# A change to a kernel

A Trainium2 kernel in raw Bass. Each change is traced through the code before it is run; then its result is given, and at the end why.

## The inputs

The reference program's inputs, by name, type and shape:

~~~text
x: float32 [100000, 32]
src: int32 [25000]
dst: int32 [25000]
edge_attr_16: float32 [25000, 16]
edge_weight: float32 [25000]
L0_gnn_kernel: float32 [16, 1024]
L0_gnn_bias: float32 [1024]
L1_gnn_W1: float32 [64, 32]
L1_gnn_b1: float32 [32]
L1_gnn_gamma1: float32 [32]
L1_gnn_beta1: float32 [32]
L1_gnn_W2: float32 [32, 32]
L1_gnn_b2: float32 [32]
L1_gnn_gamma2: float32 [32]
L1_gnn_beta2: float32 [32]
L3_gnn_beta: float32 [1]
L3_gnn_W1: float32 [32, 64]
L3_gnn_b1: float32 [64]
L3_gnn_W2: float32 [64, 32]
L3_gnn_b2: float32 [32]
~~~

## The kernel

This version passes the check below. Parts that the changes do not touch are left out, as marked.

~~~python
import concourse.bass as bass
from concourse import mybir
from contextlib import ExitStack
# ... lines 4 to 9 stand in the diff
P = 128
D = 32
BOND = 16
# ... lines 13 to 18 left out
def gnn(nc, x, src, dst, attr, weight, bond_k, bond_b, w1a, b1a, g1a, be1a, w1b, b1b, g1b, be1b,
        beta3, w3a, b3a, w3b, b3b, out):
    NODES = x.shape[0]
    EDGES = src.shape[0]
    TILES = -(-EDGES // (P * 4)) * 4
    SLOTS = P * TILES
    QUADS = TILES // 4
    FULL_P = EDGES // TILES
    REST = EDGES - FULL_P * TILES
    assert FULL_P == P - 1 and 0 < REST < TILES
    SORT_C = 256
# ... lines 30 to 34 left out
    W_AT, DST_AT, X_AT = BOND, BOND + 1, BOND + 2
    ROW = X_AT + D
    XROW = D + 1
    LOS = -(-NODES // P)
    LO_H = LOS // 2
    LAST_N = LOS * P
    XROWS = 71
    XCH = (NODES // P) // XROWS
    assert XCH * XROWS == NODES // P
    XLEFT = NODES - P * XCH * XROWS
# ... lines 45 to 51 stand in the diff
    ctx = ExitStack()
    with ctx:
        def sb(name, shape, dt=FP32):
            return ctx.enter_context(nc.sbuf_tensor(name, shape, dt))
        def pb(name, shape, dt=FP32):
            return ctx.enter_context(nc.psum_tensor(name, shape, dt))
        def sem(name):
            return ctx.enter_context(nc.semaphore(name))
        def dram(name, shape, dt=FP32):
            return nc.dram_tensor(name, shape, dt, kind="Internal").ap()
# ... lines 62 to 64 left out
        nodes_x = dram("nodes_x", (NODES, XROW))
        x1_table, x2_table, y1_table = (dram(n, (SLOTS, D)) for n in ("x1_table", "x2_table", "y1_table"))
        y2_table, y3_table = (dram(n, (SLOTS, D)) for n in ("y2_table", "y3_table"))
        h_table = dram("h_table", (SLOTS, D))
        rows = sb("rows", [P, TILES, ROW])
        x_src = rows[:, :, X_AT:ROW]
        x_dst_rows = sb("x_dst_rows", [P, TILES, XROW])
        x_dst = x_dst_rows[:, :, 0:D]
        buf_ab = sb("buf_ab", [P, 2, TILES + 2, D])
        wide_a, wide_b, wide_c = buf_ab[:, 0], buf_ab[:, 1], sb("wide_c", [P, TILES + 2, D])
        buf_a, buf_b, buf_c = (w[:, 0:TILES, :] for w in (wide_a, wide_b, wide_c))
        x_state = rows[:, :, :].rearrange("p t r -> p (t r)")[:, 0:TILES * D].rearrange("p (t d) -> p t d", d=D)
        spare = x_dst_rows[:, :, :].rearrange("p t k -> p (t k)")
# ... lines 78 to 84 left out
        early2 = x_dst_rows[:, :, :].rearrange("p t k -> p (t k)")
        cnt, tot, run, turned_last = (early2[:, n * 896:n * 896 + w] for n, w in
                                      enumerate((LOS, LOS, LOS, 7 * P)))
        ones_wide = early2[:, 4 * 896:4 * 896 + LOS]
        attr_in = rows[:, :, :].rearrange("p t r -> p (t r)")[:, 0:TILES * BOND].rearrange(
            "p (t k) -> p t k", k=BOND)
# ... lines 91 to 109 left out
        dst_index = sb("dst_index", [P, TILES], I32)
# ... lines 111 to 147 left out
        mean = sb("mean", [P, TILES])
        var = sb("var", [P, TILES])
        eps_c = sb("eps_c", [P, 1])
# ... lines 151 to 158 stand in the diff
        b1_row = sb("b1_row", [1, P])
        b2_row = sb("b2_row", [1, P])
        bn_par = sb("bn_par", [P, 4, D])
        beta_c = sb("beta_c", [P, 1])
        w3a_bd = sb("w3a_bd", [P, P])
        w3b_bd = sb("w3b_bd", [P, H2])
# ... lines 165 to 168 left out
        idle_row = sb("idle_row", [P, D])
        sums = sb("sums", [P, 2, D])
        bn_mean = sb("bn_mean", [P, D])
# ... lines 172 to 183 stand in the diff
        moves, key_turned = 0, []
        for level in range(1, ID_BITS + 1):
# ... lines 186 to 188 left out
                key_turned += [key_pair[moves % 2], key_pair[(moves + 1 + crossing) % 2]]
                moves += 2
# ... lines 191 to 201 stand in the diff
        for t in range(2):
            r = slice(H2 * t, H2 * t + H2)
            weight_loads += [(w3b_bd[r, D * t:D * t + D], w3b), (b3a_c[r, :], b3a.unsqueeze(1))]
        iotas = sem("iotas")
        ident_made = sem("ident_made")
# ... lines 207 to 210 left out
        packed_done = sem("packed_done")
        rows_stored = sem("rows_stored")
# ... lines 213 to 219 stand in the diff
        sorted_stored = sem("sorted_stored")
        keys_back = sem("keys_back")
# ... lines 222 to 232 left out
        last_known = sem("last_known")
        got_dst = [sem(f"got_dst{c}") for c in range(NC)]
# ... lines 235 to 240 stand in the diff
        h_stored = sem("h_stored")
        count_known = sem("count_known")
# ... lines 243 to 254 left out
        root_ready = sem("root_ready")
        rooted = sem("rooted")
# ... lines 257 to 263 stand in the diff
        hid_done = sem("hid_done")
        exp_ready = sem("exp_ready")
        exp_done = sem("exp_done")
        x_loaded = [sem(f"x_loaded{n}") for n in range(2)]
        x_added = sem("x_added")
        x_stored = [sem(f"x_stored{n}") for n in range(2)]
# ... lines 270 to 277 stand in the diff
                    if q < QUADS:
                        first(q, q % 2)
                    if q:
                        second(q - 1, (q - 1) % 2)
                return
            with eng.Fori(0, LOOPS) as i:
                for j in range(LOOP + 1):
                    if j < LOOP:
                        first(i * LOOP + j, j % 2)
                    if j:
                        second(i * LOOP + j - 1, (j - 1) % 2)
            first(QUADS - 1, (QUADS - 1) % 2)
            second(QUADS - 1, (QUADS - 1) % 2)
# ... lines 291 to 296 left out
        def quad(buf, q):
            return buf[:, bass.ds(q * 4, 4), :].rearrange("p t d -> p (t d)")
        def slots_norm(of, to, sq):
            return [(of[:, a:b], to[:, a:b], sq[:, a:b], mean[:, a:b], var[:, a:b]) for a, b in CHUNKS]
# ... lines 301 to 307 stand in the diff
        def _(sp):
            def by_edge(to, of):
                full = FULL_P * TILES
                yield sp.dma_start(to[0:FULL_P, 0:TILES], of[0:full].rearrange("(p t) k -> p t k", t=TILES))
                yield sp.dma_start(to[FULL_P:P, 0:REST], of[full:EDGES].unsqueeze(0))
            sp.wait_ge(keys_blank, 1)
            for to in (src_raw, key_i):
                for load in by_edge(to[:, :].unsqueeze(2), src.unsqueeze(1)):
                    load.then_inc(src_in, 16)
            sp.wait_ge(edges_blank, 1)
            for to, of in ((attr_in, attr), (key_prev[:, :].unsqueeze(2), weight.unsqueeze(1)),
                           (dst_index[:, :].unsqueeze(2), dst.unsqueeze(1))):
# ... lines 320 to 322 left out
            sp.dma_start(sorted_keys[0:1].unsqueeze(0), zero1[:, :]).then_inc(sorted_stored, 16)
# ... lines 324 to 340 left out
            sp.dma_start(last_left[:, :], node_last[full:NODES].unsqueeze(1)).then_inc(last_back, 16)
# ... lines 342 to 344 left out
            def by_slot(table):
                return table.rearrange("(p t) d -> p t d", p=P)
            sp.wait_ge(zeros_made, 1)
            for table in (y2_table, y3_table):
                for n in range(4):
                    sp.dma_start(table.rearrange("(p t) d -> p (t d)", p=P)[:, n * ZEROS:(n + 1) * ZEROS],
                                 x_ring[0][:, 0:ZEROS]).then_inc(zeros_stored, 16)
# ... lines 352 to 358 stand in the diff
                sp.dma_start(buf_b, by_slot(h_table)).then_inc(h_back, 16)
                sp.wait_ge(state_made, 2)
                sp.dma_start(by_slot(x2_table), x_state).then_inc(state_stored, 16)
                sp.wait_ge(h_put, 16 * vw * 2)
                sp.dma_start(buf_a, by_slot(h_table)).then_inc(h_back, 16)
                sp.wait_ge(state_made, 3)
                sp.dma_start(by_slot(y1_table), buf_c).then_inc(state_stored, 16)
                sp.wait_ge(y_put, 16 * (vw + 2) * 2)
                sp.wait_ge(h_put, 16 * vw * 3)
                sp.dma_start(buf_a, by_slot(h_table)).then_inc(h_back, 16)
                sp.dma_start(buf_c, by_slot(y3_table)).then_inc(y3_back, 16)
                sp.wait_ge(y3_back, 16)
                sp.wait_ge(state_stored, 16 * 3)
            narrow_or_wide(sp, layers)
        @block.scalar
        def _(act):
            act.wait_ge(blocks_blank, 1)
            for to, of in weight_loads:
# ... lines 377 to 379 left out
            def load(c):
                if c >= 2:
                    act.wait_ge(x_stored[c % 2], 16 * (c // 2))
                act.dma_start(x_ring[c % 2][:, :], x_rows(x, c)).then_inc(x_loaded[c % 2], 16)
            def pad(c, ring, tail, padded, to):
# ... lines 385 to 387 left out
                act.activation(padded[:, :, D], tail, ACT.Copy).then_inc(x_padded, 1)
                act.activation(padded[:, :, 0:D], ring, ACT.Copy).then_inc(x_padded, 1)
# ... lines 390 to 392 left out
            padded_rows = nodes_x[0:full].rearrange("(p c r) k -> c p r k", c=XCH, r=XROWS)
            left = x_ring[XCH % 2][0:XLEFT, 0:D]
            load(0)
            act.wait_ge(last_back, 32)
            for c in range(XCH):
                if c + 1 < XCH:
                    load(c + 1)
                pad(c, x_ring[c % 2][:, :].rearrange("p (r d) -> p r d", d=D),
                    last_sb[:, c * XROWS:(c + 1) * XROWS], x_pad[c % 2], padded_rows[c])
                act.wait_ge(x_added, c + 1)
                act.dma_start(x_rows(out, c), x_ring[c % 2][:, :]).then_inc(x_stored[c % 2], 16)
            act.wait_ge(x_stored[XCH % 2], 16 * (XCH // 2))
            act.dma_start(left, x[full:NODES, :]).then_inc(x_loaded[XCH % 2], 16)
            pad(XCH, left.unsqueeze(1), last_left[:, :], x_pad[XCH % 2][0:XLEFT, 0:1],
                nodes_x[full:NODES].unsqueeze(1))
# ... lines 408 to 410 left out
            def square(part):
                act.wait_ge(centred, normed[0] + part + 1)
                of = act_parts[part]
                act.activation(of[2], of[1], ACT.Square).then_inc(squared, 1)
            def root(part):
                act.wait_ge(root_ready, normed[0] + part + 1)
                v = act_parts[part][4]
                act.activation(v, v, ACT.Sqrt, bias=eps_c[:, :], scale=1.0 / D).then_inc(rooted, 1)
            def norm(parts):
                act_parts[:] = parts
                for n in range(len(parts) + 1):
                    if n < len(parts):
                        square(n)
                    if n:
                        root(n - 1)
                normed[0] += len(parts)
            act_parts = []
            def edge_norm():
                for n, (a, b) in enumerate(CHUNKS):
                    act.wait_ge(centred, normed[0] + n + 1)
                    act.activation(buf_b[:, a:b], buf_c[:, a:b], ACT.Square).then_inc(squared, 1)
                act.wait_ge(root_ready, normed[0] + NC)
                act.activation(bn_scale[:, :], bn_scale[:, :], ACT.Sqrt, bias=eps_c[:, :], scale=1.0 / EDGES)\
                    .then_inc(rooted, NC)
                normed[0] += NC
            def copy_turned(stage, blocks):
                def copy(q, s):
                    act.wait_ge(turned, stage * QUADS + q + 1)
                    act.wait_ge(lin_mm, stage * QUADS + q + 1)
                    act.activation(w_t[s][:, 0:blocks, :], ps_t[s][:, 0:blocks, :], ACT.Copy)\
                        .then_inc(copied, 1)
                return copy
            def take(stage):
                def move(q, s):
                    act.wait_ge(lin_mm, stage * QUADS + q + 3)
                    act.activation(quad(buf_c, q), ps_o[s][:, 0, :], ACT.Copy).then_inc(lin_used, 1)
                return move
            def hidden(q, s):
                act.wait_ge(hid_mm, q + 1)
                act.wait_ge(lin_mm, 3 * QUADS + q + 1)
                act.activation(r_t[s][:, :, :], ps_u[s][:, :, 0:P], ACT.Relu, bias=b3a_c[:, :])\
                    .then_inc(hid_done, 1)
            for n in range(2):
                act.wait_ge(x_stored[n], 16 * ((XCH + 2 - n) // 2))
# ... lines 455 to 472 stand in the diff
                norm(live_norm(vw))
                first_then_second(act, copy_turned(1, 2), take(1))
                edge_norm()
                first_then_second(act, copy_turned(2, 1), take(2))
# ... lines 477 to 480 left out
                act.activation(buf_b, buf_b, ACT.Exp).then_inc(exp_done, 1)
                first_then_second(act, copy_turned(3, 1), hidden)
                normed[0] = NC
            narrow_or_wide(act, layers)
        @block.gpsimd
        def _(gp):
            gp.iota(edge_id[:, 0:TILES], pattern=[[1, TILES]], base=0, channel_multiplier=TILES)\
                .then_inc(iotas, 1)
            gp.iota(edge_id[:, TILES:SORT_C], pattern=[[1, SORT_C - TILES]], base=SLOTS,
                    channel_multiplier=SORT_C - TILES).then_inc(iotas, 1)
            gp.iota(slot_id[:, :], pattern=[[1, TILES]], base=0, channel_multiplier=TILES).then_inc(iotas, 1)
            gp.iota(lo_iota[:, :], pattern=[[1, LOS]], base=0, channel_multiplier=0,
                    allow_small_or_imprecise_dtypes=True).then_inc(iotas, 1)
            gp.iota(col_i[:, :], pattern=[[1, SORT_C]], base=0, channel_multiplier=0).then_inc(iotas, 1)
            gp.iota(part_i[:, :], pattern=[[1, 1]], base=0, channel_multiplier=1).then_inc(iotas, 1)
# ... lines 496 to 502 stand in the diff
                             pattern=[[-1, P]], channel_multiplier=1).then_inc(ident_made, 1)
            gp.affine_select(out=ones_full[:, :], in_=ones_full[:, :], compare_op=ALU.is_gt, fill=0.0,
                             base=FULL_P, pattern=[[0, P]], channel_multiplier=-1).then_inc(ident_made, 1)
            def gather(to, table, index, t, signal):
                gp.indirect_dma_start(out=to, out_offset=None, in_=table,
                                      in_offset=bass.IndirectOffsetOnAxis(ap=index[:, t:t + 1], axis=0),
                                      bounds_check=table.shape[0] - 1,
                                      oob_is_err=False).then_inc(signal, 16)
            def scatter(table, index, of, t, signal):
                gp.indirect_dma_start(out=table, in_=of, in_offset=None,
                                      out_offset=bass.IndirectOffsetOnAxis(ap=index[:, t:t + 1], axis=0),
                                      bounds_check=table.shape[0] - 1, oob_is_err=False).then_inc(signal, 16)
            gp.wait_ge(edges_blank, 1)
            gp.wait_ge(src_in, 16 * 4)
            for t in range(TILES):
                gather(packed[:, t, X_AT:ROW], x, src_raw, t, got_xs)
            gp.wait_ge(rows_stored, 16)
            gp.wait_ge(src_known, 1)
            for t in range(TILES):
                gather(rows[:, t, :], edge_rows, row_index, t, got_rows)
            gp.wait_ge(dst_known, 1)
# ... lines 524 to 530 stand in the diff
            gp.wait_ge(count_known, 1)
            def layers(vw):
                gathers, puts_h, puts_y = [0], [0], [0]
                def at_live(buf, table):
                    for j in range(1, 1 + vw):
                        gather(buf[:, j, :], table, live_last, j, got_live)
                def put_h():
                    puts_h[0] += 1
                    gp.wait_ge(h_made, puts_h[0])
                    for j in range(1, 1 + vw):
                        scatter(h_table, live_slot, wide_b[:, j, :], j, h_put)
                    gp.wait_ge(h_put, 16 * vw * puts_h[0])
                def put_y(table):
                    puts_y[0] += 1
                    gp.wait_ge(y_made, puts_y[0])
                    for j in range(vw + 2):
                        scatter(table, live_y, wide_b[:, j, :], j, y_put)
                    gp.wait_ge(y_put, 16 * (vw + 2) * puts_y[0])
                gp.wait_ge(last_listed, 1)
                at_live(x_live, x1_table)
                gp.wait_ge(slot_listed, 1)
                put_h()
                gp.wait_ge(state_stored, 16 * 2)
                at_live(x_live, x2_table)
                put_h()
                gp.wait_ge(state_stored, 16 * 3)
                at_live(wide_b, y1_table)
                gp.wait_ge(y_listed, 1)
                put_y(y2_table)
                at_live(wide_b, y2_table)
                put_y(y3_table)
                at_live(wide_b, y3_table)
                put_h()
                for n in range(2):
                    gp.wait_ge(x_stored[n], 16 * ((XCH + 2 - n) // 2))
                for t in range(TILES):
                    if t % 4 == 0:
                        gp.wait_ge(lin_used, 3 * QUADS + t // 4 + 3)
                    scatter(out, tail_index, x_state[:, t, :], t, out_rows)
                gp.wait_ge(out_rows, 16 * TILES)
            narrow_or_wide(gp, layers)
        @block.vector
        def _(v):
            steps = [0]
            def step(ins):
                steps[0] += 1
                ins.then_inc(dve_step, 1)
            def settle():
                v.wait_ge(dve_step, steps[0])
            def link(ins):
                step(ins)
                settle()
            small = [0]
            def pe_does():
                small[0] += 1
                v.sem_inc(to_pe, 1)
                v.wait_ge(from_pe, small[0])
            def over_t(a, n):
                return a.unsqueeze(1).to_broadcast([P, n, D])
            step(v.memset(key_i[:, :], NODES))
            step(v.memset(src_raw[:, :], NODES))
            settle()
            v.sem_inc(keys_blank, 1)
            step(v.memset(attr_in, 0.0))
            step(v.memset(key_prev[:, :], 0.0))
            step(v.memset(dst_index[:, :], 0))
            step(v.memset(packed, 0.0))
            settle()
            v.sem_inc(edges_blank, 1)
            step(v.memset(zero1[:, :], 0.0))
# ... lines 601 to 611 stand in the diff
            link(v.tensor_copy(key_a[:, :], key_i[:, :]))
            step(v.tensor_scalar(key_b[:, :], key_a[:, :], -1.0, float(HALF - 1), ALU.mult, ALU.add))
            step(v.tensor_scalar(key_t[:, :], key_a[:, :], float(HALF), None, ALU.is_lt))
# ... lines 615 to 617 left out
            settle()
# ... lines 619 to 634 left out
            step(v.tensor_copy(packed[:, :, 0:BOND], attr_in))
            step(v.tensor_copy(packed[:, :, W_AT], key_prev[:, :]))
            step(v.tensor_copy(packed[:, :, DST_AT], dst_index[:, :]))
            settle()
            v.sem_inc(packed_done, 1)
# ... lines 640 to 673 left out
            v.sem_inc(sorted_done, 1)
# ... lines 675 to 691 left out
            v.sem_inc(src_known, 1)
# ... lines 693 to 741 left out
            v.sem_inc(last_made, 1)
            v.wait_ge(weights_in, 16 * len(weight_loads))
# ... lines 744 to 747 left out
            for c in range(XCH):
# ... lines 749 to 751 left out
                v.sem_inc(x_added, 1)
# ... lines 753 to 755 left out
            v.sem_inc(x_added, 1)
# ... lines 757 to 759 left out
            v.sem_inc(zeros_made, 1)
# ... lines 761 to 764 left out
            v.sem_inc(dst_known, 1)
            normed = [0]
            def centre(parts, n):
                of, to, _, m, _ = parts[n]
                link(v.tensor_reduce(out=m, in_=of, op=ALU.add, axis=AX.X))
                link(v.tensor_scalar(m, m, 1.0 / D, None, ALU.mult))
                link(v.tensor_tensor(to, of, bcast(m, D), ALU.subtract))
                v.sem_inc(centred, 1)
            def spread(parts, n):
                v.wait_ge(squared, normed[0] + n + 1)
                link(v.tensor_reduce(out=parts[n][4], in_=parts[n][2], op=ALU.add, axis=AX.X))
                v.sem_inc(root_ready, 1)
            def scale(parts, n):
                _, to, _, _, var_n = parts[n]
                v.wait_ge(rooted, normed[0] + n + 1)
                link(v.reciprocal(var_n, var_n))
                link(v.scalar_tensor_tensor(to, to, 0.0, bcast(var_n, D), ALU.max, ALU.mult))
# ... lines 782 to 796 left out
            def batch_norm(n, to):
                over_edges(buf_c)
                link(v.tensor_scalar(bn_mean[:, :], ps_small[:, 0:D], 1.0 / EDGES, None, ALU.mult))
                for a, b in CHUNKS:
                    link(v.tensor_tensor(buf_c[:, a:b], buf_c[:, a:b], over_t(bn_mean[:, :], b - a), ALU.subtract))
                    v.sem_inc(centred, 1)
                v.wait_ge(squared, normed[0] + NC)
                over_edges(buf_b)
                link(v.tensor_copy(bn_scale[:, :], ps_small[:, 0:D]))
                v.sem_inc(root_ready, NC)
                v.wait_ge(rooted, normed[0] + NC)
                normed[0] += NC
                link(v.reciprocal(bn_scale[:, :], bn_scale[:, :]))
                link(v.tensor_tensor(bn_scale[:, :], bn_scale[:, :], bn_par[:, 2 * n, :], ALU.mult))
                link(v.tensor_tensor(buf_c, buf_c, over_t(bn_scale[:, :], TILES), ALU.mult))
                link(v.tensor_tensor(buf_c, buf_c, over_t(bn_par[:, 2 * n + 1, :], TILES), ALU.add))
                link(v.tensor_scalar(to, buf_c, 0.0, None, ALU.max))
            def group_prefix(buf, largest=False, live_sums=False):
# ... lines 815 to 825 left out
                settle()
# ... lines 827 to 834 left out
                settle()
# ... lines 836 to 842 left out
            def tails_back(to, of):
                link(v.tensor_tensor(to[:, :, :], of[:, :, :], bcast(is_tail[:, :], D), ALU.mult))
                for d in range(D):
                    step(v.tensor_tensor_scan(to[:, ::-1, d], not_tail[:, ::-1], to[:, ::-1, d], 0.0,
                                              op0=ALU.mult, op1=ALU.add))
                settle()
                carry_back()
                for d in range(D):
# ... lines 851 to 888 stand in the diff
            settle()
            link(v.tensor_tensor(live[:, :], live[:, :], var[:, :], ALU.mult))
            link(v.tensor_reduce(out=mean[:, 0:1], in_=live[:, :], op=ALU.add, axis=AX.X))
            link(v.tensor_copy(wide[:, :], mean[:, 0:1].to_broadcast([P, D])))
# ... lines 893 to 902 stand in the diff
                link(v.tensor_tensor(work, payload, live[:, :], ALU.mult))
                link(v.scalar_tensor_tensor(work, var[:, :], float(1 << bits), work, ALU.mult, ALU.add))
# ... lines 905 to 911 left out
            def list_live(vw):
                entries = slice(1, 1 + vw)
# ... lines 914 to 917 left out
                settle()
# ... lines 919 to 922 left out
                settle()
                link(v.scalar_tensor_tensor(live_last[:, entries], live_empty[:, entries], float(NOWHERE), part,
                                            ALU.mult, ALU.add))
                v.sem_inc(last_listed, 1)
# ... lines 927 to 931 left out
                v.sem_inc(slot_listed, 1)
# ... lines 933 to 947 left out
                link(v.tensor_copy(wide[:, :], own_tail[:, 0:1].to_broadcast([P, D])))
# ... lines 949 to 953 left out
                link(v.tensor_tensor(live_ids[:, entries], part, live_empty[:, entries], ALU.subtract))
# ... lines 955 to 973 left out
                v.sem_inc(y_listed, 1)
# ... lines 975 to 977 left out
            def layers(vw):
# ... lines 979 to 985 left out
                v.wait_ge(h_stored, 16)
                v.wait_ge(state_kept, 1)
                v.wait_ge(state_stored, 16)
# ... lines 989 to 991 left out
                v.sem_inc(h_made, 1)
                v.wait_ge(h_back, 16)
                v.sem_inc(input_ready, 1)
                v.wait_ge(lin_used, 2 * QUADS + 2)
                batch_norm(0, buf_a)
                v.sem_inc(input_ready, 1)
                v.wait_ge(lin_used, 3 * QUADS + 2)
# ... lines 999 to 1001 left out
                v.sem_inc(state_made, 1)
                live_arrived()
                layer_norm(live_norm(vw))
                v.sem_inc(h_made, 1)
# ... lines 1006 to 1008 left out
                v.sem_inc(state_made, 1)
                for turn in range(2):
# ... lines 1011 to 1017 left out
                    v.sem_inc(y_made, 1)
                live_arrived()
                link(v.tensor_tensor(x_live[:, entries], x_live[:, entries], wide_b[:, entries], ALU.add))
                v.wait_ge(state_stored, 16 * 3)
                layer_norm(live_norm(vw))
                v.sem_inc(h_made, 1)
# ... lines 1024 to 1029 left out
                group_prefix(buf_c, largest=True)
                tails_back(buf_d, buf_c)
                link(v.tensor_tensor(buf_b, buf_b, buf_d, ALU.subtract))
                v.sem_inc(exp_ready, 1)
                v.wait_ge(exp_done, 1)
                link(v.tensor_tensor(buf_a, buf_a, buf_b, ALU.mult))
                group_prefix(buf_a)
                group_prefix(buf_b)
                link(v.tensor_scalar(buf_b, buf_b, 1e-30, None, ALU.max))
                link(v.reciprocal(buf_b, buf_b))
                link(v.tensor_tensor(buf_a, buf_a, buf_b, ALU.mult))
                v.sem_inc(input_ready, 1)
                def add_quad(q, s):
                    v.wait_ge(lin_mm, 3 * QUADS + q + 3)
                    v.tensor_tensor(quad(x_state, q), quad(x_state, q), ps_o[s][:, 0, :], ALU.add)\
                        .then_inc(lin_used, 1)
                first_then_second(v, add_quad, lambda q, s: None)
                v.wait_ge(lin_used, 4 * QUADS + 2)
# ... lines 1048 to 1050 left out
        @block.tensor
        def _(pe):
# ... lines 1053 to 1056 left out
            def turn_keys(keys):
                asked()
                pe.transpose(ps_t[0][:, 0, :], keys[:, 0:P], ident[:, :])
                pe.transpose(ps_t[0][:, 1, :], keys[:, P:2 * P], ident[:, :]).then_inc(from_pe, 1)
            def turn_wide(a):
                asked()
                pe.transpose(ps_small[0:D, :], a, ident[:, :]).then_inc(from_pe, 1)
            def turn_back(a):
                asked()
                pe.transpose(ps_small[:, 0:D], a, ident[0:D, 0:D]).then_inc(from_pe, 1)
            def group_carry(buf, last=TILES - 1):
                turn_wide(buf[:, last, :])
# ... lines 1069 to 1077 left out
            def turn(stage, *bufs):
                def one(q, s):
                    pe.wait_ge(copied, stage * QUADS + q + 1)
                    for n, buf in enumerate(bufs):
                        last = pe.transpose(ps_t[s][:, n, :], quad(buf, q), ident[:, :])
                    last.then_inc(turned, 1)
# ... lines 1084 to 1102 stand in the diff
                pe.matmul(ps_o[s][:, 0, :], w_t[s][:, 0, :], w1s_bd[:, :], start=False, stop=False)
                pe.matmul(ps_o[s][:, 0, :], w_t[s][:, 1, :], w1d_bd[:, :], start=False, stop=True)\
                    .then_inc(lin_mm, 1)
            def second_products(q, s):
                ready(2, q)
                pe.matmul(ps_o[s][:, 0, :], ones[0:1, :], b2_row[:, :], start=True, stop=False)
                pe.matmul(ps_o[s][:, 0, :], w_t[s][:, 0, :], w2_bd[:, :], start=False, stop=True)\
                    .then_inc(lin_mm, 1)
            def mlp_products(q, s):
                ready(3, q)
                pe.wait_ge(hid_done, q + 1)
                for u in range(2):
                    r = slice(64 * u, 64 * u + 64)
                    last = pe.matmul(ps_u[s][:, u, 0:P], w3a_bd[r, :], w_t[s][r, 0, :], start=True, stop=True)
                last.then_inc(hid_mm, 1)
                pe.wait_ge(hid_done, q + 3)
                pe.matmul(ps_o[s][:, 0, :], ones[0:1, :], b3b_row[:, :], start=True, stop=False)
                for u in range(2):
                    last = pe.matmul(ps_o[s][:, 0, H2 * u:H2 * u + H2], r_t[s][:, u, :], w3b_bd[:, :],
                                     start=False, stop=u == 1)
# ... lines 1123 to 1129 stand in the diff
            turn_wide(wide[:, :])
            def count(t, s, start=False, stop=False):
                pe.wait_ge(hot_made, 2 * t + 2)
                for h in range(2):
                    last = pe.matmul(ps_o[h][:, :, :].rearrange("p a b -> p (a b)")[:, 0:LO_H], hot_hi[s][:, :],
                                     hot_lo[s][:, h * LO_H:(h + 1) * LO_H], start=start, stop=stop)
                last.then_inc(hot_used, 1)
# ... lines 1137 to 1144 left out
            pe.sem_inc(counted, 1)
            asked()
            for h in range(2):
                part = cnt[:, h * LO_H:(h + 1) * LO_H]
                pe.matmul(ps_u[0][:, h, 0:LO_H], upper[:, :], part, start=True, stop=True)
                last = pe.matmul(ps_u[1][:, h, 0:LO_H], ones[:, :], part, start=True, stop=True)
            last.then_inc(from_pe, 1)
            asked()
            for b in range(-(-LOS // P)):
                w = min(P, LOS - b * P)
                last = pe.transpose(ps_t[b // 4][0:w, b % 4, :], run[:, b * P:b * P + w], ident[:, :])
            last.then_inc(from_pe, 1)
            pe.wait_ge(weights_in, 16 * len(weight_loads))
# ... lines 1158 to 1168 stand in the diff
            pe.wait_ge(count_known, 1)
            def layers(vw):
                turn_wide(wide[:, :])
                turn_back(carry_t[:, 1:P + 1])
                turn_wide(wide[:, :])
                pe.wait_ge(input_ready, NC + 1)
                first_then_second(None, turn(1, buf_a, buf_b), pair_products)
                over_edges()
                over_edges()
                pe.wait_ge(input_ready, NC + 2)
                first_then_second(None, turn(2, buf_a), second_products)
                over_edges()
                over_edges()
                group_carry(buf_c)
                group_carry(buf_c)
                for _ in range(2):
                    group_carry(wide_b, vw + 1)
                group_carry(buf_c)
                tail_carry(buf_d)
                group_carry(buf_a)
                group_carry(buf_b)
                pe.wait_ge(input_ready, NC + 3)
                first_then_second(None, turn(3, buf_a), mlp_products)
# ... lines 1192 to 1194 left out
def kernel(**inputs):
    import numpy as np
    import concourse.bacc as bacc
# ... lines 1198 to 1205 stand in the diff
             "L1_gnn_gamma2", "L1_gnn_beta2", "L3_gnn_beta", "L3_gnn_W1", "L3_gnn_b1", "L3_gnn_W2", "L3_gnn_b2"]
    nc = bacc.Bacc("TRN2", target_bir_lowering=False, num_devices=1)
    arrays, args = {}, []
    for name in names:
        arrays[f"in_{name}"] = a[name]
        args.append(nc.dram_tensor(f"in_{name}", a[name].shape, mb.dt.from_np(a[name].dtype),
                                   kind="ExternalInput").ap())
    args.append(nc.dram_tensor("out_x", a["x"].shape, mb.dt.float32, kind="ExternalOutput").ap())
    gnn(nc, *args)
    return run(nc, [arrays], core_ids=[0]).results[0]["out_x"]
~~~

## The check

Each version is built for the chip and then run in the instruction-level simulator with its race detector on. The run must end, and the outputs must be finite and agree with the reference within bounds. A version can fail by a data race, a semaphore race, a deadlock, NaN or inf, wrong values, a read of memory that it has not written, or a refusal by the build. The simulator fills memory that was never written with NaN and refuses most reads of bytes that still belong to an earlier tile.

## Change 1, to the kernel above

~~~diff
--- before.py
+++ after.py
@@ -4,6 +4,7 @@
 FP32 = mybir.dt.float32
 I32 = mybir.dt.int32
 F16 = mybir.dt.float16
+BF16 = mybir.dt.bfloat16
 ALU = mybir.AluOpType
 ACT = mybir.ActivationFunctionType
 AX = mybir.AxisListType
@@ -45,7 +46,11 @@
     HOT = 4
     HOT_LOOP = 28
     LOOP = 8
-    NC = -(-TILES // 32)
+    CHUNK = 28
+    NC = -(-TILES // CHUNK)
+    PARTS = 3
+    BLOCKS = BOND * D // P
+    PER_BLOCK = BOND // BLOCKS
     LOOPS = QUADS // LOOP
     ZEROS = TILES * D // 4
     assert LOOPS * LOOP == QUADS - 1
@@ -151,8 +156,10 @@
         ident = sb("ident", [P, P])
         ones = sb("ones", [P, P])
         ones_full = sb("ones_full", [P, P])
-        bond_w = sb("bond_w", [P, BOND * D])
-        bond_bd = sb("bond_bd", [P, P])
+        ident_half = sb("ident_half", [P, P], BF16)
+        spread_k = sb("spread_k", [PARTS * BOND, BLOCKS * P], BF16)
+        bond_w = sb("bond_w", [P, BLOCKS, D])
+        bond_bias = sb("bond_bias", [D, D])
         w1s_bd = sb("w1s_bd", [P, P])
         w1d_bd = sb("w1d_bd", [P, P])
         w2_bd = sb("w2_bd", [P, P])
@@ -172,12 +179,22 @@
         bn_scale = sb("bn_scale", [P, D])
         w_t = [sb(f"w_t{n}", [P, 2, P]) for n in range(2)]
         r_t = [sb(f"r_t{n}", [P, 2, P]) for n in range(2)]
-        prod = sb("prod", [P, 2, BOND * D])
+        norm_t = [sb(f"norm_t{n}", [P, 4 * P]) for n in range(2)]
         x_ring = [sb("x_ring0", [P, XROWS * D]),
                   buf_ab[:, :, :, :].rearrange("p a t d -> p (a t d)")[:, TILES * ROW:TILES * ROW + XROWS * D]]
         ps_t = [pb(f"ps_t{n}", [P, 4, P]) for n in range(2)]
         ps_u = [pb(f"ps_u{n}", [P, 2, BOND * D]) for n in range(2)]
         ps_o = [pb(f"ps_o{n}", [P, 4, P]) for n in range(2)]
+        bond_t = [w_t[n][:, :, :].rearrange("p a b -> p (a b)").bitcast(BF16)[0:PARTS * BOND, :]
+                  for n in range(2)]
+        ps_bond = [ps_o[n][:, 2:4, :].rearrange("p a b -> p (a b)").bitcast(BF16)[0:PARTS * BOND, :]
+                   for n in range(2)]
+        pairs = x_ring[0][:, 0:4 * 4 * P].rearrange("p (h b s) -> p h b s", h=2, b=2)
+        REPEATED = TILES * PARTS * BOND // 2
+        norm_again = [wide_b.rearrange("p t d -> p (t d)")[:, REPEATED + n * 4 * P:REPEATED + (n + 1) * 4 * P]
+                      for n in range(2)]
+        bond_parts = wide_b.rearrange("p t d -> p (t d)").bitcast(BF16)[:, 0:TILES * PARTS * BOND]\
+            .rearrange("p (t n k) -> p t n k", n=PARTS, k=BOND)
         ps_key = ps_t[0][:, 0:2, :].rearrange("p a b -> p (a b)")
         ps_small = ps_t[1][:, 0, :]
         key_pair = (key_a, key_b)
@@ -191,11 +208,12 @@
             moves += level + (level < ID_BITS)
         key_sorted = key_pair[moves % 2]
         weight_loads = [(bn_par[:, n, :], p.partition_broadcast(P)) for n, p in enumerate((g1a, be1a, g1b, be1b))]
-        weight_loads.append((beta_c[:, :], beta3.partition_broadcast(P)))
+        weight_loads += [(beta_c[:, :], beta3.partition_broadcast(P)),
+                         (bond_w[:, :, :], bond_k.rearrange("p (b i) -> p b i", i=D)), (bond_bias[:, :], bond_b)]
         for t in range(4):
             r = slice(32 * t, 32 * t + 32)
             weight_loads += [
-                (bond_w[r, :], bond_k), (bond_bd[r, r], bond_b), (w1s_bd[r, r], w1a[0:D, :]),
+                (w1s_bd[r, r], w1a[0:D, :]),
                 (w1d_bd[r, r], w1a[D:2 * D, :]), (w2_bd[r, r], w1b), (b1_row[0:1, r], b1a.unsqueeze(0)),
                 (b2_row[0:1, r], b1b.unsqueeze(0)), (b3b_row[0:1, r], b3b.unsqueeze(0)),
                 (w3a_bd[r, H2 * (t % 2):H2 * (t % 2) + H2], w3a)]
@@ -213,7 +231,6 @@
         weights_in = sem("weights_in")
         blocks_blank = sem("blocks_blank")
         dve_step = sem("dve_step")
-        bond_step = sem("bond_step")
         to_pe = sem("to_pe")
         from_pe = sem("from_pe")
         sorted_done = sem("sorted_done")
@@ -235,6 +252,7 @@
         got_xs = sem("got_xs")
         state_made = sem("state_made")
         state_stored = sem("state_stored")
+        state_spread = sem("state_spread")
         state_kept = sem("state_kept")
         zeros_made = sem("zeros_made")
         zeros_stored = sem("zeros_stored")
@@ -257,7 +275,12 @@
         input_ready = sem("input_ready")
         turned = sem("turned")
         copied = sem("copied")
-        bond_mm = sem("bond_mm")
+        repeated = sem("repeated")
+        parts_made = sem("parts_made")
+        bond_copied = sem("bond_copied")
+        bond_spread = sem("bond_spread")
+        pairs_made = sem("pairs_made")
+        pairs_used = sem("pairs_used")
         lin_mm = sem("lin_mm")
         lin_used = sem("lin_used")
         hid_mm = sem("hid_mm")
@@ -270,8 +293,7 @@
         out_rows = sem("out_rows")
         final_made = sem("final_made")
         block = ctx.enter_context(nc.Block())
-        CHUNKS = [(t, min(t + 32, TILES)) for t in range(0, TILES, 32)]
-        STEPS = 5
+        CHUNKS = [(t, min(t + CHUNK, TILES)) for t in range(0, TILES, CHUNK)]
         def first_then_second(eng, first, second):
             if eng is None:
                 for q in range(QUADS + 1):
@@ -301,7 +323,7 @@
         def live_norm(vw):
             cols = slice(1, 1 + vw)
             return [(x_live[:, cols], wide_b[:, cols], wide_c[:, cols], live_t[:, cols], live_empty[:, cols])]
-        NORM0 = slots_norm(x_dst, buf_a, buf_b)
+        NORM0 = slots_norm(x_dst, buf_a, buf_c)
         def bcast(a, n):
             return a.unsqueeze(len(a.shape)).to_broadcast(list(a.shape) + [n])
         @block.sync
@@ -352,7 +374,7 @@
             sp.wait_ge(input_ready, NC)
             sp.dma_start(by_slot(h_table), buf_a).then_inc(h_stored, 16)
             sp.wait_ge(state_made, 1)
-            sp.dma_start(by_slot(x1_table), buf_c).then_inc(state_stored, 16)
+            sp.dma_start(by_slot(x1_table), buf_a).then_inc(state_stored, 16)
             sp.wait_ge(count_known, 1)
             def layers(vw):
                 sp.wait_ge(h_put, 16 * vw)
@@ -455,18 +477,32 @@
             act.sem_inc(copied, 2)
             act.sem_inc(hid_done, 2)
             act_parts[:] = NORM0
-            copy = copy_turned(0, 1)
-            for n in range(NC + 3):
-                if n < NC:
-                    square(n)
-                if 1 <= n <= NC:
-                    root(n - 1)
-                if n >= 3:
-                    for q in range(CHUNKS[n - 3][0] // 4, CHUNKS[n - 3][1] // 4):
-                        copy(q, q % 2)
+            def copy_bond_and_norm(q, s):
+                act.wait_ge(turned, q + 1)
+                act.wait_ge(lin_mm, q + 1)
+                act.activation(bond_t[s], ps_bond[s], ACT.Copy).then_inc(bond_copied, 1)
+                act.activation(norm_t[s][:, :], ps_t[s][:, :, :].rearrange("p a b -> p (a b)"), ACT.Copy)\
+                    .then_inc(copied, 1)
+            def repeat(q, s):
+                if q >= 2:
+                    act.wait_ge(turned, q - 1)
+                act.activation(norm_again[s].rearrange("p (t k j) -> p t k j", k=PER_BLOCK, j=D),
+                               buf_a[:, 4 * q:4 * q + 4, :].unsqueeze(2).to_broadcast([P, 4, PER_BLOCK, D]),
+                               ACT.Copy).then_inc(repeated, 1)
+            act.wait_ge(parts_made, 1)
+            for n, (a, b) in enumerate(CHUNKS):
+                square(n)
+                root(n)
+                act.wait_ge(input_ready, n + 1)
+                for q in range(a // 4, b // 4):
+                    repeat(q, q % 2)
+                    copy_bond_and_norm(q, q % 2)
+                    if q:
+                        take(0)(q - 1, (q - 1) % 2)
+            take(0)(QUADS - 1, (QUADS - 1) % 2)
             normed[0] += NC
-            act.wait_ge(state_made, 1)
-            act.activation(x_state, buf_c, ACT.Copy).then_inc(state_kept, 1)
+            act.wait_ge(state_spread, 1)
+            act.activation(x_state, buf_b, ACT.Copy).then_inc(state_kept, 1)
             act.wait_ge(count_known, 1)
             def layers(vw):
                 norm(slots_norm(x_state, buf_a, buf_c))
@@ -496,7 +532,17 @@
             gp.memset(ident[:, :], 0.0).then_inc(ident_made, 1)
             gp.memset(ones_full[:, :], 1.0).then_inc(ident_made, 1)
             gp.memset(upper[:, :], 1.0).then_inc(ident_made, 1)
-            gp.wait_ge(ident_made, 3)
+            gp.memset(ident_half[:, :], 0.0).then_inc(ident_made, 1)
+            gp.memset(spread_k[:, :], 0.0).then_inc(ident_made, 1)
+            gp.wait_ge(ident_made, 5)
+            gp.affine_select(out=ident_half[:, :], in_=ident_half[:, :], compare_op=ALU.not_equal, fill=1.0,
+                             base=0, pattern=[[-1, P]], channel_multiplier=1).then_inc(ident_made, 1)
+            for n in range(PARTS):
+                gp.wait_ge(ident_made, 6 + n)
+                gp.affine_select(out=spread_k[:, :].rearrange("p (k j) -> p k j", j=D),
+                                 in_=spread_k[:, :].rearrange("p (k j) -> p k j", j=D),
+                                 compare_op=ALU.not_equal, fill=1.0, base=-n * BOND,
+                                 pattern=[[-1, BOND], [0, D]], channel_multiplier=1).then_inc(ident_made, 1)
             gp.affine_select(out=upper[:, :], in_=upper[:, :], compare_op=ALU.is_ge, fill=0.0, base=0,
                              pattern=[[1, P]], channel_multiplier=-1).then_inc(ident_made, 1)
             gp.affine_select(out=ident[:, :], in_=ident[:, :], compare_op=ALU.not_equal, fill=1.0, base=0,
@@ -524,7 +570,7 @@
             for n in range(2):
                 gp.wait_ge(padded_stored[n], 16 * ((XCH + 2 - n) // 2))
             for t in range(TILES):
-                gather(x_dst_rows[:, t, :], nodes_x, dst_index, t, got_dst[t // 32])
+                gather(x_dst_rows[:, t, :], nodes_x, dst_index, t, got_dst[t // CHUNK])
             gp.wait_ge(h_stored, 16)
             gp.wait_ge(zeros_stored, 16 * 8)
             gp.wait_ge(state_stored, 16)
@@ -601,11 +647,10 @@
             step(v.memset(ones[:, :], 1.0))
             step(v.memset(eps_c[:, :], LN_EPS))
             step(v.memset(ones_wide, 1.0))
-            for t in (bond_bd, w1s_bd, w1d_bd, w2_bd, w3a_bd, w3b_bd):
+            for t in (w1s_bd, w1d_bd, w2_bd, w3a_bd, w3b_bd):
                 step(v.memset(t[:, :], 0.0))
             settle()
             v.sem_inc(blocks_blank, 1)
-            v.sem_inc(bond_step, STEPS)
             v.sem_inc(lin_used, 2)
             v.wait_ge(iotas, 6)
             v.wait_ge(src_in, 16 * 4)
@@ -851,38 +896,33 @@
                     step(v.scalar_tensor_tensor(to[:, :, d], from_next[:, :], carry[:, d:d + 1], to[:, :, d],
                                                 ALU.mult, ALU.add))
                 settle()
-            def bond_quad(q, s):
+            step(v.tensor_copy(bond_parts[:, :, 0], rows[:, :, 0:BOND]))
+            settle()
+            for n in range(1, PARTS):
+                link(v.tensor_tensor(rows[:, :, 0:BOND], rows[:, :, 0:BOND], bond_parts[:, :, n - 1], ALU.subtract))
+                link(v.tensor_copy(bond_parts[:, :, n], rows[:, :, 0:BOND]))
+            v.sem_inc(parts_made, 1)
+            v.wait_ge(zeros_stored, 16 * 8)
+            v.sem_inc(pairs_made, 2)
+            def pairs_quad(q, s):
                 for h in range(2):
-                    t = q * 4 + 2 * h
-                    done = STEPS * q + STEPS + 2 * h
-                    v.wait_ge(bond_mm, q * 2 + h + 1)
-                    v.tensor_tensor(prod[:, :, :].rearrange("p t (k i) -> p t k i", k=BOND),
-                                    ps_u[h][:, :, :].rearrange("p t (k i) -> p t k i", k=BOND),
-                                    bcast(rows[:, bass.ds(t, 2), 0:BOND], D), ALU.mult).then_inc(bond_step, 1)
-                    v.wait_ge(bond_step, done + 1)
-                    v.tensor_reduce(out=buf_c[:, bass.ds(t, 2), :],
-                                    in_=prod[:, :, :].rearrange("p t (k i) -> p t i k", k=BOND),
-                                    op=ALU.add, axis=AX.X).then_inc(bond_step, 1)
-                    v.wait_ge(bond_step, done + 2)
-                v.wait_ge(lin_mm, q + 3)
-                v.tensor_tensor(quad(buf_c, q), quad(buf_c, q), ps_o[s][:, 0, :], ALU.add)\
-                    .then_inc(bond_step, 1)
-                v.wait_ge(bond_step, STEPS * q + 2 * STEPS)
-            for n in range(NC + 3):
-                if n < NC:
-                    a, b = CHUNKS[n]
-                    v.wait_ge(got_dst[n], 16 * (b - a))
-                    centre(NORM0, n)
-                if 1 <= n <= NC:
-                    spread(NORM0, n - 1)
-                if 2 <= n <= NC + 1:
-                    scale(NORM0, n - 2)
-                    v.sem_inc(input_ready, 1)
-                if n >= 3:
-                    for q in range(CHUNKS[n - 3][0] // 4, CHUNKS[n - 3][1] // 4):
-                        bond_quad(q, q % 2)
+                    v.wait_ge(bond_spread, 2 * q + h + 1)
+                    if h:
+                        v.wait_ge(lin_mm, q + 2)
+                    else:
+                        v.wait_ge(pairs_used, q)
+                    v.tensor_tensor(pairs[:, h], ps_u[h][:, :, :],
+                                    norm_t[s][:, :].unsqueeze(1).to_broadcast([P, 2, 4 * P]), ALU.mult)\
+                        .then_inc(pairs_made, 1)
+            for n, (a, b) in enumerate(CHUNKS):
+                v.wait_ge(got_dst[n], 16 * (b - a))
+                centre(NORM0, n)
+                spread(NORM0, n)
+                scale(NORM0, n)
+                v.sem_inc(input_ready, 1)
+                for q in range(a // 4, b // 4):
+                    pairs_quad(q, q % 2)
             normed[0] += NC
-            v.sem_inc(lin_used, QUADS)
             link(v.tensor_copy(dst_last[:, :], x_dst_rows[:, :, D]))
             step(v.tensor_scalar(live[:, :], dst_last[:, :], float(SLOTS), None, ALU.is_lt))
             step(v.tensor_scalar(var[:, :], src_index[:, :], float(NODES), None, ALU.is_lt))
@@ -893,10 +933,13 @@
             pe_does()
             link(v.tensor_reduce(out=mean[0:D, 0:1], in_=ps_small[0:D, :], op=ALU.max, axis=AX.X))
             link(v.tensor_copy(count_i[:, :], mean[0:D, 0:1]))
+            v.wait_ge(lin_used, QUADS + 2)
             group_prefix(buf_c)
-            tails_back(buf_b, buf_c)
-            link(v.tensor_tensor(buf_c, x_src, buf_b, ALU.add))
+            v.wait_ge(h_stored, 16)
+            link(v.tensor_tensor(buf_a, x_src, buf_c, ALU.add))
             v.sem_inc(state_made, 1)
+            tails_back(buf_b, buf_a)
+            v.sem_inc(state_spread, 1)
             v.sem_inc(count_known, 1)
             def to_live(payload, bits, vw):
                 work = key_b[:, 0:TILES]
@@ -1084,19 +1127,38 @@
                 return one
             def ready(stage, q):
                 pe.wait_ge(copied, stage * QUADS + q + 3)
-                if stage:
-                    pe.wait_ge(lin_used, stage * QUADS + q + 1)
+                pe.wait_ge(lin_used, stage * QUADS + q + 1)
+            def turn_bond_and_norm(q, s):
+                pe.wait_ge(repeated, q + 1)
+                pe.wait_ge(copied, q + 1)
+                for t in range(4):
+                    pe.transpose(ps_bond[s][:, t * P:(t + 1) * P],
+                                 bond_parts[:, 4 * q + t].rearrange("p n k -> p (n k)"), ident_half[:, :])
+                for t in range(4):
+                    last = pe.transpose(ps_t[s][:, t, :], norm_again[s][:, t * P:(t + 1) * P], ident[:, :])
+                last.then_inc(turned, 1)
             def bond_products(q, s):
+                pe.wait_ge(bond_copied, q + 1)
+                for h in range(2):
+                    pe.wait_ge(pairs_made, 2 * q + h + 1)
+                    for b in range(2):
+                        block = 2 * h + b
+                        last = pe.matmul(ps_u[h][:, b, :], spread_k[:, block * P:(block + 1) * P], bond_t[s],
+                                         start=True, stop=True)
+                    last.then_inc(bond_spread, 1)
                 ready(0, q)
+                for t in range(4):
+                    pe.matmul(ps_o[s][:, 0, D * t:D * t + D], norm_t[s][0:D, t * P:(t + 1) * P], bond_bias[:, :],
+                              start=t == 0, stop=False)
+                if q + 1 < QUADS:
+                    turn_bond_and_norm(q + 1, 1 - s)
                 for h in range(2):
-                    pe.wait_ge(bond_step, STEPS * q + 1 + 2 * h)
-                    for t in range(2):
-                        r = slice(32 * (2 * h + t), 32 * (2 * h + t) + 32)
-                        last = pe.matmul(ps_u[h][:, t, :], w_t[s][r, 0, :], bond_w[r, :], start=True, stop=True)
-                    last.then_inc(bond_mm, 1)
-                pe.wait_ge(bond_step, STEPS * q)
-                pe.matmul(ps_o[s][:, 0, :], w_t[s][:, 0, :], bond_bd[:, :], start=True, stop=True)\
-                    .then_inc(lin_mm, 1)
+                    pe.wait_ge(pairs_made, 2 * q + h + 3)
+                    for t in range(4):
+                        for b in range(2):
+                            last = pe.matmul(ps_o[s][:, 0, D * t:D * t + D], pairs[:, h, b, t * P:(t + 1) * P],
+                                             bond_w[:, 2 * h + b, :], start=False, stop=h + b + t == 5)
+                    last.then_inc(lin_mm if h else pairs_used, 1)
             def pair_products(q, s):
                 ready(1, q)
                 pe.matmul(ps_o[s][:, 0, :], ones[0:1, :], b1_row[:, :], start=True, stop=False)
@@ -1123,7 +1185,7 @@
                 last.then_inc(lin_mm, 1)
             pe.sem_inc(lin_mm, 2)
             pe.sem_inc(hot_used, HOT)
-            pe.wait_ge(ident_made, 6)
+            pe.wait_ge(ident_made, 12)
             for n in range(2 * PART_TURNS):
                 turn_keys(key_turned[n])
             turn_wide(wide[:, :])
@@ -1158,11 +1220,10 @@
             asked()
             pe.matmul(ps_small[:, 0:D], rb3a_w[:, :], w3b_bd[0:H2, 0:D], start=True, stop=False)
             pe.matmul(ps_small[:, 0:D], ones[0:1, :], b3b_row[:, 0:D], start=False, stop=True).then_inc(from_pe, 1)
-            def turn_ready(q, s):
-                if q * 4 % 32 == 0:
-                    pe.wait_ge(input_ready, q * 4 // 32 + 1)
-                turn(0, buf_a)(q, s)
-            first_then_second(None, turn_ready, bond_products)
+            pe.wait_ge(parts_made, 1)
+            turn_bond_and_norm(0, 0)
+            for q in range(QUADS):
+                bond_products(q, q % 2)
             turn_wide(wide[:, :])
             group_carry(buf_c)
             tail_carry(buf_b)
@@ -1198,8 +1259,8 @@
     from concourse import mybir as mb
     from concourse.bass_utils import run_bass_kernel_spmd as run
     a = {k: np.ascontiguousarray(v) for k, v in inputs.items()}
-    a["L0_gnn_kernel"] = np.ascontiguousarray(a["L0_gnn_kernel"].reshape(16, 32, 32).transpose(2, 0, 1)
-                                              .reshape(32, 512))
+    a["L0_gnn_kernel"] = np.ascontiguousarray(a["L0_gnn_kernel"].reshape(4, 4, 32, 32).transpose(1, 3, 0, 2)
+                                              .reshape(128, 128))
     a["L0_gnn_bias"] = np.ascontiguousarray(a["L0_gnn_bias"].reshape(32, 32).T)
     names = ["x", "src", "dst", "edge_attr_16", "edge_weight", "L0_gnn_kernel", "L0_gnn_bias",
              "L1_gnn_W1", "L1_gnn_b1", "L1_gnn_gamma1", "L1_gnn_beta1", "L1_gnn_W2", "L1_gnn_b2",
~~~

### Trace

1. The diff, in order.
 - BF16, CHUNK=28, NC, PARTS=3, BLOCKS and PER_BLOCK are added.
 - SBUF: `ident_half`, `spread_k`, `bond_bias` and `norm_t[2]` arrive; `bond_w` becomes [P,4,32]; `bond_bd` and `prod` go.
 - Aliases: `bond_t` on `w_t`, `ps_bond` on columns 2:4 of `ps_o`, `pairs` on `x_ring[0]`, `norm_again` and `bond_parts` on `wide_b`.
 - Weight loads follow the new shapes.
 - Semaphores: `bond_step` and `bond_mm` go; `state_spread`, `repeated`, `parts_made`, `bond_copied`, `bond_spread`, `pairs_made` and `pairs_used` arrive.
 - NORM0 squares into `buf_c`. `x1_table` is stored from `buf_a`.
 - Scalar: `repeat`, `copy_bond_and_norm`, `take(0)`; `x_state` is copied from `buf_b`.
 - GpSimd: two more memsets and four more selects on `ident_made`; `got_dst[t // CHUNK]`.
 - Vector: bond parts, `pairs_quad`, and a new state order.
 - Tensor: `turn_bond_and_norm`, a new `bond_products`, and the wait of 12.
 - Host: the kernel weight is permuted.

2. `ident_made`: five memsets give 5, the `ident_half` select gives 6, and the `spread_k` selects wait for 6, 7, 8 and give 7, 8, 9. Three older selects give 12, which agrees with `pe.wait_ge(ident_made, 12)`.

3. Values. `spread_k` holds 1 where p = 16n + k, across 32 columns j. Block b thus covers k = 4b..4b+3, with column kk*32+j. The host order `transpose(1, 3, 0, 2)` gives [kk, j, block, i], so row (kk, j) of `bond_w[:, block]` matches the rows of `pairs`. The bias uses `norm_t[s][0:D]`, the first copy of j. The arithmetic agrees.

4. PSUM banks. `ps_bond[s]` shares a bank with `ps_o[s][:, 0, :]`. Per the Trainium skill's PSUM page, a 2-byte transpose clears the bank's bits. Does it hit an open group? `turn_bond_and_norm(q + 1, 1 - s)` stands inside the group of quad q, but in the other bank. Group q opens with `start=t == 0`, which clears its whole bank, so t=1..3 overwrite and later products add. `h + b + t == 5` is true only for h=1, b=1, t=3.
 Does this transpose collide with the read in `take(0)(q - 1)`? It waits for `repeated` q+2, signalled by `repeat(q+1)`, which follows that take on the Scalar queue. The ScalarE queue is strict FIFO per the skill's TensorE page, and `copied` counts in this kernel lean on in-order completion too.

5. First trips for deadlock. Start values: `copied` 2, `lin_mm` 2, `lin_used` 2, `pairs_made` 2.
 - q=0: the spreads need `bond_copied` 1 and `pairs_made` 1 then 2. Products need 3 and 4, made by vector after `bond_spread` 1 and 2. Then `lin_mm` is 3, releasing `take(0)(0)`.
 - Middle q: `pairs_quad` needs `pairs_used` q and `lin_mm` q+2, both from quad q-1.
 - At a chunk's end PE holds at `repeated` q+2, while vector can still finish quad q, since both spreads of q precede that hold. It then centres the next chunk.
 - Last quad: the turn is skipped by `if q + 1 < QUADS`. Takes raise `lin_used` to QUADS+2, as vector requires. No cycle.

6. `pairs`: the zero stores read `x_ring[0]`, and `v.wait_ge(zeros_stored, 16 * 8)` precedes its first new write. Half 0 is reused after `pairs_used` q and half 1 after `lin_mm` q+2. `ps_u[h]` is rewritten after `pairs_made` 2q+h+1, which counts the read of quad q-1, half h. All are held.

7. `norm_t[s]`: who writes it before vector reads it? The writer is Scalar:
 `act.activation(bond_t[s], ps_bond[s], ACT.Copy).then_inc(bond_copied, 1)`
 and after it
 `act.activation(norm_t[s][:, :], ps_t[s]...)` with `.then_inc(copied, 1)`.
 The vector reader is `v.tensor_tensor(pairs[:, h], ps_u[h][:, :, :], norm_t[s][:, :].unsqueeze(1)...)`. Its waits are `bond_spread` 2q+h+1, plus `pairs_used` q for h=0 or `lin_mm` q+2 for h=1. Neither vector nor those lines wait on `copied`.
 Does `bond_spread` carry it indirectly? PE raises it after `bond_copied` q+1 and `pairs_made` 2q+h+1. `bond_copied` is raised by the activation that stands before the `norm_t` one, so it says nothing of the later one. The PE wait that does cover it, `ready(0, q)` with `copied` >= q+3, comes after both spread matmuls.

8. Numbers for q=0: `copied` is 2 from `act.sem_inc(copied, 2)`, and becomes 3 when `norm_t[0]` is written. `bond_spread` can reach 1 and 2 with `copied` at 2. `pairs_used` 0 is free and `lin_mm` 2 is preset. So vector may start both halves with `norm_t[0]` unwritten.
 Middle, q=20: `bond_spread` 41 needs `bond_copied` 21 and `pairs_made` 41; `pairs_used` 20 and `lin_mm` 22 come from quad 19. PE asked only for `copied` 22 by then, which is quad 19's copy. The copy of quad 20 raises `copied` to 23. Nothing orders it before the read.
 Last quad: the same waits, one half each. Could the preceding `turn_bond_and_norm(q)` give the edge? It comes before the copy and cannot depend on it. The suspicion stands on every trip.

9. The reverse direction: the overwrite of `norm_t[s]` waits for `lin_mm` q+1, that is the products of q-2, which waited for vector's `pairs_made`. PE's bias read waits on `copied` q+3. Those hold; the vector read alone is bare.

10. Would q=0 read unwritten bytes in practice? The Scalar copy starts right after the bond copy and has 512 elements, about 0.6 µs by the skill's ScalarE figures. PE meanwhile needs a semaphore hop, a weight load and two matmuls of N=512, at a similar or greater time. The data may well be in place by luck, so the missing edge itself is the surer sign.

11. `bond_parts` covers part of `wide_b`, where `x_ring[1]` may also lie. Printed vector lines show no wait on the last `x_stored[1]`, but lines 757 to 759 are left out and decide it. Nothing is concluded.

12. State tail. `buf_a` is rewritten after `h_stored`. `x1_table` now needs only tail rows. `tails_back(buf_b, buf_a)` spreads the tail's value, with `x_src` equal inside a sorted group. The printed `v.wait_ge(state_kept, 1)` and `v.wait_ge(state_stored, 16)` follow. Where the omitted lines write is not decided here.

13. Weighing. The deciding fault is the vector read of `norm_t[s]` against Scalar's write, unordered for both halves from q=0 on. The possible `x_ring[1]` overlap is also a race but rests on hidden lines. An unwritten or NaN read at q=0 is possible only if timing is unlucky. The forecast is that the race detector reports a data race on `norm_t`.

Verdict before the run: it fails with a data race (chance of passing: 6 in 100).

### Result

The version failed with a data race.

~~~text
RaceCondition: Single-core race (core 0)
READ(norm_t0) without proper synchronization with prior op WRITE(norm_t0) which is Activation instruction #104, but this READ is only synchronized with Activation instructions through #103.
Prior Instruction I-308 : ACT Activation out=[dt.float32@norm_t0_set:[[512, 128], [1, 512]]] in=[dt.float32@ps_t0_set:[[512, 128], [1, 512]], 0, 1, 0] func=ActivationFunctionType.Copy  update:S[copied]++1
Current Instruction I-13715 : DVE TensorTensor wait:S[pairs_used]>=0 out=[dt.float32@x_ring0_set:[[2272, 128], [1, 1024]]] in=[dt.float32@ps_u0_set:[[1024, 128], [1, 1024]], dt.float32@norm_t0_set:[[512, 128], [0, 2], [1, 512]]] op=AluOpType.mult  update:S[pairs_made]++1
~~~

## Trying a fix

Steps 7 and 8 found it: I-13715 is `pairs_quad`'s DVE read of `norm_t0`, I-308 the `copied` activation, #104; the read is ordered only through #103. A direct vector wait for `copied` of q+3 covers both halves; no second printed place shows this slip.

~~~diff
--- before.py
+++ after.py
@@ -906,4 +906,5 @@
             v.sem_inc(pairs_made, 2)
             def pairs_quad(q, s):
+                v.wait_ge(copied, q + 3)
                 for h in range(2):
                     v.wait_ge(bond_spread, 2 * q + h + 1)
~~~

`copied` starts at 2 and quad q's `norm_t` copy makes it q+3, so both reads follow that write. Later increments come from the same Scalar queue, after the counted ones. That copy needs `turned` q+1 and `lin_mm` q+1, neither of which needs vector's quad q, so no cycle forms. No memory or semaphore is added. The remaining risk is a later fault, in the state tail or behind left-out lines, that the early stop hid. Chance of passing: 77 in 100.

The patched version passed the check.

The pass confirms that the `copied` wait cures the race without closing a cycle; the patched version was not run on a chip. The wait covers both halves and keeps the whole change. It gives up only vector's freedom to start before the `norm_t[s]` copy of quad q has ended, which the read needs anyway. The hidden later fault that the forecast feared did not show.

## Why change 1 failed

The deciding rule, borne out by the message and the pass, is that a read must be ordered behind the completion of the write that fills its operand. Before the change only PE read the copied tiles in this stage, behind `ready(0, q)`.

A chip would be exposed too: the Trainium skill's architecture page says that engines synchronize only through semaphores and calls unsynced access a real hazard.

The trace in hindsight. Step 7 decided it, and step 8's figures recount correctly: for q=20, `bond_spread` 41, `pairs_made` 41, `pairs_used` 20, `lin_mm` 22, PE's earlier `copied` 22 and the needed 23. The message confirms the q=0 case, half 0. Step 1 slips in a name: it lists `NC` as added, but the kernel already had `NC`, and the change only replaces its divisor 32 by `CHUNK`.

Step 10 rested on estimated timing and rightly gave it less weight than the missing edge. Steps 11 and 12 left points open on left-out lines; the `x_ring[1]` doubt touches lines that the patched version also has, and its pass settles that only in the simulator. Step 13 goes too far where it calls that overlap also a race, since the detector reported none in the patched version. The same pass supports step 2's count of 12 and step 5's finding of no cycle.

To carry over. When two compute instructions of one engine fill different buffers and raise separate semaphores, check for each reader on another engine that its waits, direct or through other engines, reach the instruction whose output it reads or a later compute instruction or drain of the same in-order queue. A chain through the earlier instruction alone does not cover the later one.
